# A change to a kernel

A Trainium2 kernel in raw Bass. Each change is traced through the code before it is run; then its result is given, and at the end why.

## The inputs

From the reference program:

~~~python
kernel_name = 'mk_xattn_ffn_d4_seqx_r8_e30cd0'
~~~

The reference program's inputs, by name, type and shape:

~~~text
x: float32 [4, 256, 128]
ctx_1024: float32 [4, 1601, 128]
mask_SxS2_fk1: float32 [256, 1601]
mask_1x1xSxS2_ik0: int32 [1, 1, 256, 1601]
L0_xattn_Wq: float32 [128, 128]
L0_xattn_bq: float32 [128]
L0_xattn_Wk: float32 [128, 128]
L0_xattn_bk: float32 [128]
L0_xattn_Wv: float32 [128, 128]
L0_xattn_bv: float32 [128]
L0_xattn_Wo: float32 [128, 128]
L0_xattn_bo: float32 [128]
L0_ffn_w_gate: float32 [512, 128]
L0_ffn_w_up: float32 [512, 128]
L0_ffn_w_down: float32 [128, 512]
L1_xattn_Wk: float32 [128, 128]
L1_xattn_Wv: float32 [128, 128]
L1_xattn_bv: float32 [128]
L1_xattn_Wq: float32 [128, 128]
L1_xattn_bq: float32 [128]
L1_xattn_Wo: float32 [128, 128]
L1_xattn_bo: float32 [128]
L1_ffn_ln1_w: float32 [128]
L1_ffn_ln1_b: float32 [128]
L1_ffn_w_qkv: float32 [128, 384]
L1_ffn_w_proj: float32 [128, 128]
L1_ffn_ln2_w: float32 [128]
L1_ffn_ln2_b: float32 [128]
L1_ffn_gate_w: float32 [128, 8]
L1_ffn_gate_b: float32 [8]
L1_ffn_w1: float32 [8, 128, 512]
L1_ffn_w2: float32 [8, 512, 128]
L2_xattn_w_q: float32 [128, 1024]
L2_xattn_w_k: float32 [128, 1024]
L2_xattn_w_v: float32 [128, 1024]
L2_xattn_w_o: float32 [1024, 128]
L2_ffn_clip_x: float32 [1]
L2_ffn_clip_down: float32 [1]
L2_ffn_w_gate: float32 [352, 128]
L2_ffn_w_up: float32 [352, 128]
L2_ffn_w_down: float32 [128, 352]
L3_xattn_Wq: float32 [128, 128]
L3_xattn_bq: float32 [128]
L3_xattn_Wk: float32 [128, 128]
L3_xattn_bk: float32 [128]
L3_xattn_Wv: float32 [128, 128]
L3_xattn_bv: float32 [128]
L3_xattn_Wo: float32 [128, 128]
L3_xattn_bo: float32 [128]
L3_ffn_U1: float32 [128, 32]
L3_ffn_V1: float32 [32, 512]
L3_ffn_b1: float32 [512]
L3_ffn_U2: float32 [512, 32]
L3_ffn_V2: float32 [32, 128]
L3_ffn_b2: float32 [128]
~~~

## The kernel

This version passes the check below. Parts that the changes do not touch are left out, as marked.

~~~python
from contextlib import ExitStack
import numpy as np
import concourse.bass as bass
from concourse import mybir
F32 = mybir.dt.float32
BF16 = mybir.dt.bfloat16
I32 = mybir.dt.int32
ALU = mybir.AluOpType
ACT = mybir.ActivationFunctionType
X = mybir.AxisListType.X
P = 128
D = 128
B, S, SC = 4, 256, 1601
TT = B * S // P
KT = (SC + P - 1) // P
SCP = KT * P
HEADS = 16
# ... lines 18 to 24 left out
EXPERTS, HID = 8, 512
# ... lines 26 to 29 left out
def pipelined(eng, total, unroll, lag, step, peel=1):
    for v in range(min(peel, total // unroll)):
        for k in range(unroll):
            step(v, k)
    if total > unroll * peel:
        with eng.Fori(peel, total // unroll) as v:
            for k in range(unroll):
                step(v, k)
    for i in range(total, total + lag):
        step(i // unroll, i % unroll)
class Link:
    def __init__(self, eng, sem, per_step=0):
        self.eng, self.sem, self.per_step = eng, sem, per_step
        self.base, self.n = 0, 0
    def at(self, t):
        self.base, self.n = t * self.per_step, 0
# ... lines 46 to 49 left out
class Core:
    def __init__(self, nc, ctx, inp):
        self.nc, self.ctx, self.inp = nc, ctx, inp
        self.sems = []
        self.x = self.sb(ctx, "x", [P, TT, D], F32)
        self.xn = self.sb(ctx, "xn", [P, TT, D], F32)
        self.xnT = self.sb(ctx, "xnT", [P, B * S], F32)
        self.ctxT = self.sb(ctx, "ctxT", [P, B, SCP], F32)
        self.ident = self.sb(ctx, "ident", [P, P], F32)
        self.identb = self.sb(ctx, "identb", [P, P], BF16)
        self.ones = self.sb(ctx, "ones", [P, P], F32)
        self.eps = self.sb(ctx, "eps", [P, 1], F32)
        self.bank = [ctx.enter_context(nc.psum_tensor(f"bank{i}", [P, 512], F32)) for i in range(4)]
        self.wide = [ctx.enter_context(nc.psum_tensor(f"wide{i}", [P, 1024], F32)) for i in range(2)]
        self.bank += [w[:, 512 * i:512 * (i + 1)] for w in self.wide for i in range(2)]
    def sb(self, ctx, name, shape, dt):
        return ctx.enter_context(self.nc.sbuf_tensor(name, shape, dt))
    def sem(self, name):
        self.sems.append(self.nc.alloc_semaphore(name=name))
        return self.sems[-1]
# ... lines 70 to 75 left out
    loaded, made = core.sem("start_loaded"), core.sem("start_made")
    with nc.Block() as block:
        @block.sync
        def _(sp):
            sp.dma_start(core.x[:, :, :], core.inp["x"].rearrange("(t p) d -> p t d", p=P)).then_inc(loaded, 16)
            sp.dma_start(core.ident[:, :], core.inp["ident"]).then_inc(loaded, 16)
            sp.wait_ge(loaded, 16 * 2)
        @block.vector
        def _(dve):
            dve.memset(core.ones[:, :], 1.0)
            dve.memset(core.eps[:, :], LN_EPS)
            dve.wait_ge(loaded, 16 * 2)
            dve.tensor_copy(core.identb[:, :], core.ident[:, :]).then_inc(made, 1)
            dve.wait_ge(made, 1)
def layernorm_stage(core, name, src, dst, dstT=None, affine=None, loads=(), ahead=()):
    nc = core.nc
    loaded, affine_in = core.sem(name + "_loaded"), core.sem(name + "_affine_in")
    chain, dev_ready, dev_done = core.sem(name + "_chain"), core.sem(name + "_var"), core.sem(name + "_std")
    normed, turned, copied = core.sem(name + "_normed"), core.sem(name + "_turned"), core.sem(name + "_copied")
# ... lines 95 to 101 left out
        block = ctx.enter_context(nc.Block())
        @block.sync
        def _(sp):
            n = 0
            if affine:
                for i in range(2):
                    sp.dma_start(wb[:, i, :], affine[i].partition_broadcast(P)).then_inc(affine_in, 16)
            for tile, dram in loads:
                sp.dma_start(tile, dram).then_inc(loaded, 16)
                n += 1
            for tile, dram, sem in ahead:
                sp.dma_start(tile, dram).then_inc(sem, 16)
            if n:
                sp.wait_ge(loaded, 16 * n)
        @block.scalar
        def _(act):
            act.wait_ge(dev_ready, 1)
            act.activation(std[:, :], var[:, :], ACT.Sqrt).then_inc(dev_done, 1)
            if dstT is not None:
                act.wait_ge(turned, 1)
                act.activation(dstT[:, 0:512], core.bank[0][:, :], ACT.Copy).then_inc(copied, 1)
        @block.tensor
        def _(pe):
            if dstT is not None:
                for t in range(TT):
                    pe.wait_ge(normed, t + 1)
                    ins = pe.transpose(core.bank[t // 4][:, (t % 4) * P:(t % 4 + 1) * P], dst[:, t, :], core.ident[:, :])
                    if t % 4 == 3:
                        ins.then_inc(turned, 1)
# ... lines 131 to 187 left out
        block = ctx.enter_context(nc.Block())
        kbank, vbank, qbank = core.bank[0:2], core.bank[2:4], core.bank[4:6]
        @block.sync
        def _(sp):
            if from_ctx:
                def load(v, k):
                    if isinstance(v, int) and 2 * v + k >= nb:
                        return
                    if not isinstance(v, int) or v > 0:
                        sp.wait_ge(v_ready, ng * (2 * v + k - 1))
                    sp.dma_start(ctxb[:, k, :], core.inp["ctxT"][:, 2 * v + k, :]).then_inc(ctx_in[k], 16)
                pipelined(sp, nb, 2, 0, load)
            for tile, dram in late_loads:
                sp.dma_start(tile, dram).then_inc(late, 16)
            if late_loads:
                sp.wait_ge(late, 16 * len(late_loads))
# ... lines 204 to 312 left out
def attention_stage(core, name, acc, wo, heads, dh, nk, load_operands, dmas, load_values, scores_rhs, lhs, vtile, mask):
    nc = core.nc
    units, kts = B * heads, (nk + P - 1) // P
    tiles = 2 * units
    UN = 8
    RING = UN // 2
    EXP, TURN, RECIP, PV, OUT, ACC = 1, 3, 3, 4, 5, 6
# ... lines 320 to 325 left out
    loaded = [core.sem(f"{name}_loaded{i}") for i in range(RING)]
# ... lines 327 to 330 left out
     acc_done, setup, passed) = (core.sem(f"{name}_{s}") for s in names)
    turned_out = [core.sem(f"{name}_turned_out{i}") for i in range(2)]
    s_bank, t_bank, u_bank, o_bank = core.bank[0:4], core.bank[4:6], core.bank[6], core.bank[7]
    with ExitStack() as ctx:
# ... lines 335 to 342 left out
        block = ctx.enter_context(nc.Block())
        def live(v, k, lag):
            return not isinstance(v, int) or 0 <= UN * v + k - lag < tiles
# ... lines 346 to 353 left out
        def _(sp):
            def step(v, k):
                u = RING * v + k
                if not isinstance(v, int) or v > 0:
                    sp.wait_ge(scores_ready, nch * (2 * u - 6))
                load_operands(sp, *place(u), k, loaded[k])
                if not isinstance(v, int) or v > 0:
                    sp.wait_ge(pv_done, 2 * u - 6)
                load_values(sp, *place(u), k, v_loaded[k])
            pipelined(sp, units, RING, 0, step)
        @block.tensor
        def _(pe):
            def score_chunk(v, k, c):
# ... lines 367 to 372 left out
                at, w = chunks[c]
                pe.matmul(s_bank[c][:, 0:w], lhs(k // 2, k % 2), scores_rhs(k // 2, b, at, w),
                          start=True, stop=True).then_inc(scores_ready, 1)
            def turn_group(v, k, g):
                t = UN * v + k - TURN
                kt, m = groups[g]
                bank, before = turns(v, k, g)
# ... lines 380 to 388 left out
            def value_group(v, k, g):
                t, c = UN * v + k - PV, (k - PV) // 2
                bank, before = turns(v, k - PV + TURN, g)
# ... lines 392 to 450 left out
        def _(dve):
# ... lines 452 to 455 left out
            def maxima(v, k, cs):
                t = UN * v + k
                for c in cs:
                    at, w = chunks[c]
# ... lines 460 to 493 left out
def bias_stage(core, name, acc, bv, wo_t, bo):
    nc = core.nc
    spread, mixed, added = core.sem(name + "_spread"), core.sem(name + "_mixed"), core.sem(name + "_added")
    with ExitStack() as ctx:
        bvb = core.sb(ctx, name + "_bvb", [P, P], F32)
        row = core.sb(ctx, name + "_row", [P, D], F32)
        block = ctx.enter_context(nc.Block())
        @block.tensor
        def _(pe):
            pe.wait_ge(spread, 1)
            pe.matmul(core.bank[0][:, 0:D], bvb[:, :], wo_t, start=True, stop=True).then_inc(mixed, 1)
        @block.vector
        def _(dve):
            dve.tensor_scalar(bvb[:, :], core.ones[:, :], bv, None, ALU.mult).then_inc(spread, 1)
            dve.wait_ge(mixed, 1)
            dve.tensor_tensor(row[:, :], core.bank[0][:, 0:D], bo, ALU.add).then_inc(added, 1)
            dve.wait_ge(added, 1)
            dve.tensor_tensor(acc[:, :, :], acc[:, :, :], row[:, :].unsqueeze(1).broadcast_to([P, TT, D]),
                              ALU.add).then_inc(added, 1)
            dve.wait_ge(added, 2)
def wide_project_stage(core, name, heads, dh, wq_blocks, wk_blocks, bq, scale, wv, qk_parts, v_rows):
# ... lines 515 to 522 left out
    w_in = [core.sem(f"{name}_w_in{i}") for i in range(2)]
# ... lines 524 to 526 left out
    with ExitStack() as ctx:
# ... lines 528 to 533 left out
        block = ctx.enter_context(nc.Block())
# ... lines 535 to 572 left out
        def _(pe):
# ... lines 574 to 592 left out
            def values(v, k):
# ... lines 594 to 596 left out
                for kt in range(KT):
                    for c, (at, w) in enumerate(halves):
# ... lines 599 to 601 left out
                        pe.matmul(vbank[(KT * nh * k + n) % 2][:, 0:w], ctxb[:, k, kt * P:(kt + 1) * P],
                                  wv[:, at:at + w], start=True, stop=True).then_inc(v_ready, 1)
            pipelined(pe, B, 2, 0, values)
        @block.scalar
        def _(act):
            def queries(v, k):
                m = 2 * v + k
                if not isinstance(v, int) or v > 0:
                    act.wait_ge(qk_stored[k], 16 * v)
                for j in range(per):
                    for c in range(2):
                        act.wait_ge(qk_ready, 2 * per * m + 2 * j + c + 1)
                        act.activation(qk[:, k, j, c * 512:(c + 1) * 512], qkbank[c][:, :], ACT.Copy).then_inc(qk_evac, 1)
            over_blocks(act, queries)
# ... lines 616 to 638 left out
def ffn0_stage(core, w):
# ... lines 640 to 644 left out
     added) = (core.sem("ffn0_" + s) for s in names)
    with ExitStack() as ctx:
# ... lines 647 to 664 left out
        block = ctx.enter_context(nc.Block())
        g_bank, u_bank, t_bank, d_bank = core.bank[0:2], core.bank[2:4], core.bank[4:6], core.bank[6:8]
        tb = [t_bank[i][:, :].bitcast(BF16) for i in range(2)]
        def live(v, k, lag):
            return not isinstance(v, int) or 0 <= 2 * v + k - lag < TT
        def early(v, k, lag, n):
            return isinstance(v, int) and 2 * v + k - lag < n
        @block.tensor
        def _(pe):
            pe.wait_ge(wc, 1)
            pe.matmul(g_bank[0][:, 0:3], core.ones[:, :], part[:, :], start=True, stop=True).then_inc(sums_ready, 1)
# ... lines 676 to 680 left out
            def step(v, k):
                t = 2 * v + k
                if live(v, k, 0):
# ... lines 684 to 686 left out
                    pe.matmul(u_bank[k][:, :], xqT[:, bass.ts(t, P)], wq[:, 1, :], start=True, stop=True).then_inc(gu_ready, 1)
                if live(v, k, 1):
# ... lines 689 to 701 left out
                    ins.then_inc(down_ready, 1)
            pipelined(pe, TT, 2, 1, step, peel=2)
        @block.scalar
        def _(act):
# ... lines 706 to 708 left out
            def step(v, k):
                t = 2 * v + k
                if live(v, k, 0):
# ... lines 712 to 714 left out
                    act.activation(gs[:, k, :], g_bank[k][:, :], ACT.Silu, scale=fgu[:, 0, bass.ts(t, 1)]).then_inc(silu_done, 1)
                if live(v, k, 1):
                    j = 1 - k
                    act.wait_ge(h_turned, t)
                    if not early(v, k, 1, 2):
                        act.wait_ge(down_ready, t - 2)
# ... lines 721 to 723 left out
        def _(dve):
# ... lines 725 to 750 left out
            def step(v, k):
                t = 2 * v + k
                if live(v, k, 0):
# ... lines 754 to 762 left out
                    dve.tensor_scalar(hf[:, k:k + 1], ham[:, k:k + 1], mean[:, 2:3], None, ALU.mult)
                    hl(dve.tensor_scalar(hsc[:, k:k + 1], hsc[:, k:k + 1], 127.0, None, ALU.mult))
                    hl(dve.tensor_scalar(hs[:, k, :], hs[:, k, :], hsc[:, k:k + 1], ROUND, ALU.mult, ALU.add))
                    if not early(v, k, 0, 2):
                        dve.wait_ge(h_turned, t - 1)
                    dve.tensor_scalar(hq[:, k, :], hs[:, k, :], ROUND, 127.0, ALU.subtract, ALU.min).then_inc(h_quantized, 1)
                if live(v, k, 1):
                    j = 1 - k
                    dve.wait_ge(down_ready, t)
# ... lines 772 to 848 stand in the diff
            link(dve.tensor_reduce(best[:, :], lg[:, :, :], X, ALU.max))
# ... lines 850 to 872 stand in the diff
             "exp_done", "gu_ready", "silu_done", "gu_read", "down_ready", "scaled", "out_turned", "w_copied", "xq_ready")
    (chain, w_quantized, w_turned, w_ready, col_ready, col_turned, top_ready, top_spread, exp_done, gu_ready,
     silu_done, gu_read, down_ready, scaled, out_turned, w_copied, xq_ready) = (core.sem("ffn2_" + s) for s in names)
    top_done = core.sem("ffn2_top_done")
    N = B * S
    NC = len(FF2_CHUNKS)
    with ExitStack() as ctx:
        sb = lambda n, shape, dt: core.sb(ctx, "ffn2_" + n, shape, dt)
# ... lines 881 to 900 left out
        block = ctx.enter_context(nc.Block())
        bank = core.bank
# ... lines 903 to 908 left out
        def _(pe):
# ... lines 910 to 915 left out
            for r in range(2):
                pe.wait_ge(col_ready, r + 1)
                pe.transpose(bank[7][0:1, 0:P], col[:, :], core.ident[:, :]).then_inc(col_turned, 1)
                pe.wait_ge(top_ready, r + 1)
                pe.matmul(bank[7][:, 128:129], core.ones[0:1, :], top[:, :], start=True, stop=True).then_inc(top_spread, 1)
# ... lines 921 to 932 left out
            for c in range(2):
# ... lines 934 to 936 left out
                ins.then_inc(down_ready, 1)
# ... lines 938 to 944 left out
        def _(act):
# ... lines 946 to 950 left out
            act.activation(gs[0:1, 0, 0:1], core.ones[0:1, 0:1], ACT.Silu).then_inc(w_ready, 1)
# ... lines 952 to 961 left out
        def _(dve):
            link = Link(dve, chain)
# ... lines 964 to 977 left out
            def scale_of(r, data):
# ... lines 979 to 981 left out
                dve.tensor_reduce(top[:, :], bank[7][0:1, 0:P], X, ALU.max).then_inc(top_ready, 1)
# ... lines 983 to 1002 left out
            for c in range(2):
                dve.wait_ge(down_ready, c + 1)
# ... lines 1005 to 1010 left out
def ffn3_stage(core, u1, v1, b1, u2, v2, b2):
    nc = core.nc
    names = ("p_ready", "p_out", "h_ready", "gelu_done", "q_ready", "q_out", "o_ready", "biased", "added", "stored")
    p_ready, p_out, h_ready, gelu_done, q_ready, q_out, o_ready, biased, added, stored = (core.sem("ffn3_" + s) for s in names)
    NC = FF3 // P
    with ExitStack() as ctx:
# ... lines 1017 to 1019 left out
        block = ctx.enter_context(nc.Block())
        bank = core.bank
        half = lambda c: slice(c * 512, (c + 1) * 512)
        @block.tensor
        def _(pe):
            for c in range(2):
                pe.matmul(bank[c][0:RANK, :], u1, core.xnT[:, half(c)], start=True, stop=True).then_inc(p_ready, 1)
            for c in range(2):
                pe.wait_ge(p_out, c + 1)
                for i in range(NC):
                    if c:
                        pe.wait_ge(gelu_done, i + 1)
                    pe.matmul(bank[2 + i][:, :], v1[:, i * P:(i + 1) * P], pT[:, half(c)],
                              start=True, stop=True).then_inc(h_ready, 1)
            for c in range(2):
                pe.wait_ge(gelu_done, NC * (c + 1))
# ... lines 1036 to 1045 left out
        def _(act):
            for c in range(2):
                for i in range(NC):
                    act.wait_ge(h_ready, NC * c + i + 1)
                    act.activation(hT[:, c, i, :], bank[2 + i][:, :], ACT.Gelu_apprx_tanh, bias=b1[:, i:i + 1]).then_inc(gelu_done, 1)
        @block.vector
        def _(dve):
            for c in range(2):
                dve.wait_ge(p_ready, c + 1)
                dve.tensor_copy(pT[:, half(c)], bank[c][0:RANK, :]).then_inc(p_out, 1)
            dve.tensor_tensor(core.x[:, :, :], core.x[:, :, :], b2.unsqueeze(1).broadcast_to([P, TT, D]), ALU.add).then_inc(biased, 1)
            for c in range(2):
                dve.wait_ge(q_ready, c + 1)
                dve.tensor_copy(qT[:, half(c)], bank[c][0:RANK, :]).then_inc(q_out, 1)
            dve.wait_ge(biased, 1)
            for c in range(2):
                dve.wait_ge(o_ready, c + 1)
                dve.tensor_tensor(core.x[:, 4 * c:4 * c + 4, :], core.x[:, 4 * c:4 * c + 4, :],
                                  bank[6 + c][:, :].rearrange("p (t d) -> p t d", d=D), ALU.add).then_inc(added, 1)
        @block.sync
        def _(sp):
            out = core.inp["out"].rearrange("(t p) d -> p t d", p=P)
            for c in range(2):
                sp.wait_ge(added, c + 1)
                sp.dma_start(out[:, 4 * c:4 * c + 4, :], core.x[:, 4 * c:4 * c + 4, :]).then_inc(stored, 16)
            sp.wait_ge(stored, 32)
def quad_attention_stage(core, name, acc, wot, load_operands, load_values, ks, qx, vs, mask, maskT):
    nc = core.nc
    UNITS, QUADS = B * HEADS, B * HEADS // 4
    RING, PRT, V_RING = 6, 6, 3
    TURN = 3
    half = (SC + 1) // 2
    PIECES = [(qt, at, min(half, SC - at)) for qt in range(2) for at in (0, half)]
    GROUPS = [(kt, min(2, KT - kt)) for kt in range(0, KT, 2)]
# ... lines 1080 to 1084 left out
     recip_done, normed, mixed, mixed_out, out_ready, added, setup) = (core.sem(f"{name}_{s}") for s in names)
    loaded = [core.sem(f"{name}_loaded{i}") for i in range(RING)]
# ... lines 1087 to 1089 left out
    with ExitStack() as ctx:
# ... lines 1091 to 1101 left out
        block = ctx.enter_context(nc.Block())
# ... lines 1103 to 1120 left out
        def _(sp):
            for u in range(UNITS):
                b, h = u // HEADS, u % HEADS
                if u >= RING:
                    sp.wait_ge(turned, NG * (u - RING + 1))
                load_operands(sp, b, h, u % RING, loaded[u % RING])
                if u % 4 == 0:
                    q = u // 4
                    if q >= V_RING:
                        sp.wait_ge(pv_done, q - V_RING + 1)
                    load_values(sp, b, h, q % V_RING, v_loaded[q % V_RING])
        @block.tensor
        def _(pe):
            def bank_free(s, item):
                if at_slot[s, item] < 3:
                    return
                t, before = slots[at_slot[s, item] - 3]
# ... lines 1138 to 1145 left out
            def score_piece(s, n):
# ... lines 1147 to 1152 left out
                qt, at, w = PIECES[n]
# ... lines 1154 to 1158 left out
            def turned_group(s, g):
# ... lines 1160 to 1167 left out
                for j in range(m):
                    at, keys = (kt + j) * P, min(P, SC - (kt + j) * P)
# ... lines 1170 to 1246 left out
        def _(act):
# ... lines 1248 to 1261 left out
            for s in range(LAST):
                for g in range(NG):
# ... lines 1264 to 1270 left out
                    if g == 3 and pair_rows(s) is not None:
                        p = pair_rows(s)
                        at = 2 * p % RING
# ... lines 1274 to 1345 left out
def row_quad_stage(core, name, acc, wot, load_operands, load_values, ks, qs, vs, mask):
    nc = core.nc
    UNITS, QUADS = B * HEADS, B * HEADS // 4
    RING, PRT, V_RING = 4, 6, 3
    half = (SC + 1) // 2
    PIECES = [(qt, at, min(half, SC - at)) for qt in range(2) for at in (0, half)]
    GROUPS = [[(qt, kt) for kt in range(g, g + 4)] for qt in range(2) for g in range(0, KT - 1, 4)] + [[(0, KT - 1), (1, KT - 1)]]
# ... lines 1353 to 1358 left out
     normed, mixed, mixed_out, out_ready, added, setup) = (core.sem(f"{name}_{s}") for s in names)
    loaded = [core.sem(f"{name}_loaded{i}") for i in range(RING)]
    v_loaded = [core.sem(f"{name}_v_loaded{i}") for i in range(V_RING)]
    S_WIDE, BANKS, U_BANK = core.wide, core.bank[0:3], core.bank[3]
    def live(s, lag):
        return 0 <= s - lag < UNITS
# ... lines 1365 to 1399 left out
        block = ctx.enter_context(nc.Block())
        @block.sync
        def _(sp):
            for u in range(UNITS):
                b, h = u // HEADS, u % HEADS
                if u >= RING:
                    sp.wait_ge(scored, 4 * (u - RING) + 4)
                load_operands(sp, b, h, u % RING, loaded[u % RING])
                if u % 4 == 0:
                    q = u // 4
                    if q >= V_RING:
                        sp.wait_ge(pv_done, q - V_RING + 1)
                    load_values(sp, b, h, q % V_RING, v_loaded[q % V_RING])
# ... lines 1413 to 1606 left out
def project_stage(core, name, w, bias, scale, src, src_in, ck, k_rows, q_rows, v_rows, row=None, mask_work=()):
# ... lines 1608 to 1629 left out
        block = ctx.enter_context(nc.Block())
# ... lines 1631 to 1704 left out
        def _(pool):
            for c in range(2):
                pool.wait_ge(qpart2, c + 1)
                pool.tensor_tensor(half(qp[:, 2, :], c), half(qf, c), half(qp[:, 1, :], c), ALU.subtract).then_inc(qpart3, 1)
            for n in range(total):
                pool.wait_ge(part2, n + 1)
                pool.tensor_tensor(part(n, 2), left(n), part(n, 1), ALU.subtract).then_inc(part3, 1)
# ... lines 1712 to 1755 left out
def masked_head_layer(core, name, ln, acc, replaced):
    nc, inp = core.nc, core.inp
# ... lines 1758 to 1760 left out
    STACK, RING, V_RING, LAST_ROW = 72, 6 if replaced else 4, 3, MAX_ROW + 6
    half = (SC + 1) // 2
    with ExitStack() as ctx:
        sb = lambda n, shape, dt=F32: core.sb(ctx, f"{name}_{n}", shape, dt)
# ... lines 1765 to 1797 left out
                def step(dve):
                    if first:
                        dve.wait_ge(mask_in, 16 * sum(sem is mask_in for _, _, sem in ahead))
                    return change(dve, out[:, at:at + size], given[:, at:at + size])
# ... lines 1802 to 1825 left out
def self_attention_layer(core, name, acc, qkv_w, zeros, wot):
    nc = core.nc
    UNITS, PAIRS, QUADS = B * HEADS, B * HEADS // 2, B * HEADS // 4
    PER_BATCH, KTS = HEADS // 2, S // P
    STACK, ROWS_AT, TURN, PV, OUT = 72, 2, 3, 6, 7
# ... lines 1831 to 1836 left out
    with ExitStack() as ctx:
# ... lines 1838 to 1850 left out
        loaded = [core.sem(f"{name}_loaded{i}") for i in range(PER_BATCH)]
# ... lines 1852 to 1862 left out
        block = ctx.enter_context(nc.Block())
# ... lines 1864 to 1872 left out
        def _(sp):
            for i in range(PER_BATCH):
                for h in (2 * i, 2 * i + 1):
                    keys = k_parts[0, h, :, :, :].rearrange("i d c -> (i d) c").unsqueeze(0).broadcast_to([3, 24, B * S])
                    sp.dma_start(ks[0:STACK, h, :], keys).then_inc(loaded[i], 16)
                    sp.dma_start(qx[0:STACK, h, :], q_stack[h, :, :, :, :].rearrange("j i d c -> (j i d) c")).then_inc(loaded[i], 16)
                if i == 0:
                    sp.dma_start(vs[:, :, :], v_rows[0, :, :, :]).then_inc(v_loaded, 16)
            sp.wait_ge(v_loaded, 16)
# ... lines 1882 to 2012 left out
        def _(dve):
            dve.memset(U_BANK[:, 0:S], 0.0).then_inc(setup, 1)
            for t in range(LAST):
# ... lines 2016 to 2022 left out
                if batch_at(t, 9) is not None:
                    b = batch_at(t, 9)
                    tiles = acc[:, 2 * b:2 * b + 2, :]
# ... lines 2026 to 2058 left out
def pair_layer(core, name, acc, wq, wk, wv, wo):
    nc = core.nc
    DH, GROUPS = 64, B * HEADS // 2
    STEPS, SPARE = 2 * GROUPS, KT * P - SC
    RING = core.bank[0:3]
    U_BANK, S_WIDE = core.bank[3], core.wide
    SLOTS = ("T0", "T1", "X0", "T2", "T3", "X1", "O", "T4", "T5", "X2", "T6", "X3")
# ... lines 2066 to 2070 left out
    def has(s, k):
        kind = SLOTS[k][0]
# ... lines 2073 to 2084 left out
    PIECES = [(0, 1024), (1024, SC - 1024)]
    def score_count(s, p, h):
        return 4 * s + 2 * p + h + 1
    with ExitStack() as ctx:
# ... lines 2089 to 2094 left out
        zeros = core.sb(ctx, name + "_zeros", [P, 1024], F32)
# ... lines 2096 to 2099 left out
        block = ctx.enter_context(nc.Block())
# ... lines 2101 to 2103 left out
        def flat(g):
            return sc[:, g % 2, :, :].rearrange("p h c -> p (h c)")
        @block.tensor
        def _(pe):
            def bank_free(s, k):
                before, j = s, k
                while True:
                    before, j = (before, j - 3) if j >= 3 else (before - 1, j + len(SLOTS) - 3)
# ... lines 2112 to 2121 left out
            def scores(s, p):
# ... lines 2123 to 2126 left out
                at, width = PIECES[p]
# ... lines 2128 to 2137 left out
            def turn(s, k, i):
                t = s - 1
                bank_free(s, k)
                if i == 0:
                    pe.wait_ge(cleared, 1)
                    pe.wait_ge(exp_done, 2 * t + 1)
                if i == 3:
                    pe.wait_ge(exp_done, 2 * t + 2)
                for j in range(4 * i, min(4 * i + 4, 2 * KT)):
                    ins = pe.transpose(RING[k % 3][:, (j % 4) * P:(j % 4 + 1) * P], flat(t)[:, j * P:(j + 1) * P],
                                       core.ident[:, :])
                ins.then_inc(item_ready, 1)
# ... lines 2150 to 2165 left out
            def emit(s, k):
                if not has(s, k):
                    return
                kind, i = SLOTS[k][0], int(SLOTS[k][1:] or 0)
# ... lines 2170 to 2209 left out
        def take(eng, copy, scaled, s, k, freed):
            if not has(s, k):
                return
            kind, i = SLOTS[k][0], int(SLOTS[k][1:] or 0)
# ... lines 2214 to 2229 left out
        def _(act):
            copy = lambda out, src: act.activation(out, src, ACT.Copy)
            for s in range(-2, STEPS + 2):
                for k in (0, 1, 2, 3, 4, 7, 8, 10):
                    take(act, copy, None, s, k, freed_by_act)
                if 0 <= s < STEPS:
                    act.wait_ge(max_ready, s + 1)
                    for h in range(2):
                        if h == 0 and s >= 4:
                            act.wait_ge(recip_done, s - 3)
                        act.activation(sc[:, s % 2, h, 0:SC], sc[:, s % 2, h, 0:SC], ACT.Exp, bias=nmx[:, s % 2, h:h + 1],
                                       scale=1.0, accum_out=tot[:, s % 4, h:h + 1]).then_inc(exp_done, 1)
        @block.vector
        def _(dve):
# ... lines 2244 to 2247 left out
            def drain(s, p):
                at, w = PIECES[p]
                for h in range(2):
# ... lines 2251 to 2253 left out
                    dve.tensor_tensor_reduce(sc[:, s % 2, h, at:at + w], S_WIDE[h][:, 0:w], zeros[:, 0:w], 1.0, LOWEST,
                                             ALU.add, ALU.max, mx[:, s % 2, h, p:p + 1]).then_inc(drained, 1)
            for s in range(-2, STEPS + 2):
# ... lines 2257 to 2276 left out
                if 0 <= s < STEPS:
                    drain(s, 1)
                    dve.wait_ge(drained, score_count(s, 1, 1))
                    dve.tensor_reduce(nmx[:, s % 2, :], mx[:, s % 2, :, :], X, ALU.max, negate=True).then_inc(max_ready, 1)
# ... lines 2281 to 2287 left out
        def _(dve):
            dve.memset(tile, 0.0).then_inc(done, 1)
            dve.wait_ge(done, 1)
def build(nc, inp):
    with ExitStack() as top:
        core = Core(nc, top, inp)
# ... lines 2294 to 2301 left out
        with ExitStack() as ctx:
            sb = lambda n, shape, dt=F32: core.sb(ctx, n, shape, dt)
            wv, wot, cols, bo = sb("a1_wv", [P, D]), sb("a1_wot", [P, 1, D]), sb("a1_cols", [P, 2]), sb("a1_bo", [P, D])
            zeros = sb("a1_zeros", [P, 512])
# ... lines 2306 to 2313 left out
        with ExitStack() as ctx:
            sb = lambda n, shape, dt=F32: core.sb(ctx, n, shape, dt)
            y = sb("f1_y", [P, TT, D])
            layernorm_stage(core, "ln1f", core.x, y)
            with ExitStack() as inner:
                sbi = lambda n, shape, dt=F32: core.sb(inner, n, shape, dt)
                w, wot, zeros = sbi("m1_w", [P, 3, D]), sbi("m1_wot", [P, D]), sbi("m1_zeros", [P, 512])
                layernorm_stage(core, "ln1s", y, core.xn, core.xnT, affine=(inp["ln1_w"], inp["ln1_b"]), loads=[
                    (w[:, :, :], inp["m1_w"]), (wot[:, :], inp["m1_wot"])])
# ... lines 2323 to 2332 stand in the diff
            wq, wk, wv = (sb("a2_" + n, [P, HEADS * 64]) for n in ("wq", "wk", "wv"))
            wo = sb("a2_wo", [P, HEADS // 2, D])
            layernorm_stage(core, "ln2a", core.x, core.xn, core.xnT, loads=[
                (wq[:, :], inp["a2_wq"]), (wk[:, :], inp["a2_wk"]), (wv[:, :], inp["a2_wv"]), (wo[:, :, :], inp["a2_wo"])])
            pair_layer(core, "a2", core.x, wq, wk, wv, wo)
        core.end_layer()
        with ExitStack() as ctx:
            sb = lambda n, shape, dt=F32: core.sb(ctx, n, shape, dt)
# ... lines 2341 to 2356 left out
            ffn3_stage(core, u1[:, :], v1[:, :], b1, u2, v2[:, :], b2[:, :])
def lay_out(inputs):
    g = {k: np.asarray(v) for k, v in inputs.items()}
    a = {"x": g["x"].reshape(B * S, D), "ident": np.eye(P, dtype=np.float32)}
    ctxT = np.zeros((P, B, SCP), np.float32)
    ctxT[:, :, :SC] = g["ctx_1024"].transpose(2, 0, 1)
    a["ctxT"] = ctxT
    a["mask0"] = g["mask_SxS2_fk1"]
    a["mask3"] = g["mask_1x1xSxS2_ik0"].reshape(S, SC)
# ... lines 2366 to 2371 stand in the diff
        a[n + "_cols"] = np.stack([g[pre + k] for k in ("bq", "bk", "bv")], 1)
        a[n + "_bo"] = g[pre + "bo"]
    a["f0_w"] = np.stack([g["L0_ffn_w_gate"].T, g["L0_ffn_w_up"].T,
                          g["L0_ffn_w_down"].T.reshape(4, P, D).transpose(1, 0, 2).reshape(P, FF0)], 1)
    a["a1_wq"], a["a1_wk"], a["a1_wv"] = g["L1_xattn_Wq"].T, g["L1_xattn_Wk"], g["L1_xattn_Wv"].T
    a["a1_wot"], a["a1_bo"] = g["L1_xattn_Wo"].T, g["L1_xattn_bo"]
    a["a1_cols"] = np.stack([g["L1_xattn_bq"], g["L1_xattn_bv"]], 1)
    a["m1_w"] = g["L1_ffn_w_qkv"].reshape(D, 3, D)
    a["m1_wot"] = g["L1_ffn_w_proj"]
# ... lines 2381 to 2402 left out
def kernel(**inputs):
# ... lines 2404 to 2407 left out
    inp = {n: nc.dram_tensor("in_" + n, a.shape, mybir.dt.from_np(a.dtype), kind="ExternalInput").ap()
           for n, a in arrays.items()}
    inp["out"] = nc.dram_tensor("out_x", (B * S, D), F32, kind="ExternalOutput").ap()
# ... lines 2411 to 2413 left out
~~~

## The check

Each version is built for the chip and then run in the instruction-level simulator with its race detector on. The run must end, and the outputs must be finite and agree with the reference within bounds. A version can fail by a data race, a semaphore race, a deadlock, NaN or inf, wrong values, a read of memory that it has not written, or a refusal by the build. The simulator fills memory that was never written with NaN and refuses most reads of bytes that still belong to an earlier tile. The race detector takes semaphore waits and drains, with what follows from them, as order. Queue order serves between TensorE's matmuls and transposes, except in the row-tile case below; on another engine it does not order a compute instruction's write after an earlier compute instruction's read, whatever the distance. It also counts as data races, when nothing orders them, two engines on one PSUM bank and 32-partition quadrant, reads included; two matmuls from different row tiles of one tiling mode into one bank and quadrant; and two Pool instructions in which different Q7 cores both read or both write the same 16 partitions, the cores being counted from each operand's start partition. A wait on an engine's compute instruction covers its earlier compute instructions. Most reads of SBUF or PSUM bytes last written under another tensor's name are refused, padding included.

## Change 1, to the kernel above

~~~diff
--- before.py
+++ after.py
@@ -772,77 +772,131 @@
                     tile = core.x[:, t - 1, :]
                     dve.scalar_tensor_tensor(tile, d_bank[j][:, 0:D], hf[:, j:j + 1], tile, ALU.mult, ALU.add).then_inc(added, 1)
             pipelined(dve, TT, 2, 1, step, peel=2)
-def moe_stage(core, y, zT, w1, w2, gw, gb, rank):
+def routed_moe_stage(core, y, z, w1, w2s, w_in, gw, gb, rank, upper, steps):
     nc = core.nc
+    SLOTS, RING = TT + EXPERTS - 1, 4
+    GROUPS = [(0, 1), (1, 3), (3, 7), (7, SLOTS)]
+    sorted_in = nc.dram_tensor("moe_sorted_in", (SLOTS * P, D), F32, kind="Internal").ap()
+    sorted_out = nc.dram_tensor("moe_sorted_out", (SLOTS * P, D), F32, kind="Internal").ap()
     gc = core.sem("moe_chain")
-    names = ("logits_ready", "up_ready", "gelu_done", "down_ready", "added")
-    logits_ready, up_ready, gelu_done, down_ready, added = (core.sem("moe_" + s) for s in names)
-    w_in = [core.sem(f"moe_w_in{i}") for i in range(2)]
-    steps = 2 * EXPERTS
+    names = ("logits_ready", "picked", "counted", "ranks_ready", "count_ready", "placed", "slots_ready", "scattered",
+             "turned", "turned_in", "up_ready", "gelu_done", "down_ready", "drained", "stored", "summed", "blank", "filled")
+    (logits_ready, picked, counted, ranks_ready, count_ready, placed, slots_ready, scattered, turned, turned_in, up_ready,
+     gelu_done, down_ready, drained, stored, summed, blank, filled) = (core.sem("moe_" + s) for s in names)
+    loaded = [core.sem(f"moe_loaded{i}") for i in range(len(GROUPS))]
+    up_in = [core.sem(f"moe_up_in{i}") for i in range(RING)]
+    gathered = [core.sem(f"moe_gathered{i}") for i in range(2)]
+    group_of = [i for i, (a, b) in enumerate(GROUPS) for _ in range(a, b)]
     with ExitStack() as ctx:
-        w1b = core.sb(ctx, "moe_w1b", [P, 2, HID], F32)
-        w2b = core.sb(ctx, "moe_w2b", [P, 2, 4, D], F32)
-        hid = core.sb(ctx, "moe_hid", [P, 2, 4, 512], F32)
-        lg = core.sb(ctx, "moe_lg", [P, TT, EXPERTS], F32)
-        best = core.sb(ctx, "moe_best", [P, TT], F32)
-        pick = core.sb(ctx, "moe_pick", [P, TT, EXPERTS], F32)
+        sb = lambda n, shape, dt=F32: core.sb(ctx, "moe_" + n, shape, dt)
+        lg, pick, best = sb("lg", [P, TT, EXPERTS]), sb("pick", [P, TT, EXPERTS]), sb("best", [P, TT])
+        local = sb("local", [P, EXPERTS])
+        over, tiles = sb("over", [P, EXPERTS, EXPERTS]), sb("tiles", [P, EXPERTS])
+        before, base, after = sb("before", [P, EXPERTS, EXPERTS]), sb("base", [P, EXPERTS]), sb("after", [P, EXPERTS])
+        at, row, row_i = sb("at", [P, TT, EXPERTS]), sb("row", [P, TT]), sb("row_i", [P, TT], mybir.dt.uint32)
+        passed, which = sb("passed", [P, SLOTS, EXPERTS]), sb("which", [P, SLOTS])
+        which_i = sb("which_i", [P, SLOTS], I32)
+        slots_in, xT = sb("slots_in", [P, SLOTS, D]), sb("xT", [P, 2, P])
+        hid, out = sb("hid", [P, 2, 4, P]), sb("out", [P, SLOTS, D])
+        zeros = sb("zeros", [P, D])
+        got, w1b = sb("got", [P, TT, D]), sb("w1b", [P, RING, HID])
         block = ctx.enter_context(nc.Block())
-        up_bank, down_bank, g_bank = core.bank[0:4], core.bank[4:6], core.bank[6]
-        def live(v, k, lag):
-            return not isinstance(v, int) or 0 <= 4 * v + k - lag < steps
-        def early(v, k, lag, n):
-            return isinstance(v, int) and 4 * v + k - lag < n
+        g_bank, up_bank, t_bank, d_bank = core.bank[0], core.bank[1:3], core.bank[3:5], core.bank[5:7]
+        n_bank = core.bank[7]
         @block.sync
         def _(sp):
-            def step(v, k):
-                e = 2 * v + k
-                if not isinstance(v, int) or v > 0:
-                    sp.wait_ge(down_ready, 2 * (e - 1))
-                sp.dma_start(w1b[:, k, :], w1[e]).then_inc(w_in[k], 16)
-                sp.dma_start(w2b[:, k, :, :], w2[e]).then_inc(w_in[k], 16)
-            pipelined(sp, EXPERTS, 2, 0, step)
+            def load_up(s):
+                e = sp.value_load(which_i[0:1, s:s + 1], min_val=0, max_val=EXPERTS - 1)
+                sp.dma_start(w1b[:, s % RING, :], w1[bass.ds(e, 1), :, :].rearrange("o p h -> (o p) h")).then_inc(up_in[s % RING], 16)
+            sp.wait_ge(blank, 1)
+            sp.dma_start(sorted_in.rearrange("(s p) d -> p s d", p=P),
+                         zeros[:, :].unsqueeze(1).broadcast_to([P, SLOTS, D])).then_inc(filled, 16)
+            sp.wait_ge(slots_ready, 1)
+            for s in range(RING):
+                load_up(s)
+            sp.wait_ge(scattered, 16 * TT)
+            for i, (a, b) in enumerate(GROUPS):
+                sp.dma_start(slots_in[:, a:b, :], sorted_in[a * P:b * P, :].rearrange("(s p) d -> p s d", p=P)).then_inc(loaded[i], 16)
+            for s in range(SLOTS):
+                if s + RING < SLOTS:
+                    sp.wait_ge(up_ready, s + 1)
+                    load_up(s + RING)
+                sp.wait_ge(drained, s + 1)
+                sp.dma_start(sorted_out[s * P:(s + 1) * P, :], out[:, s, :]).then_inc(stored, 16)
+        @block.gpsimd
+        def _(pool):
+            pool.memset(zeros[:, :], 0.0).then_inc(blank, 1)
+            pool.wait_ge(placed, 1)
+            pool.wait_ge(filled, 16)
+            for t in range(TT):
+                pool.indirect_dma_start(sorted_in[:, :], bass.IndirectOffsetOnAxis(ap=row_i[:, t:t + 1], axis=0), z[:, t, :],
+                                        None).then_inc(scattered, 16)
+            pool.wait_ge(stored, 16 * SLOTS)
+            for t in range(TT):
+                pool.indirect_dma_start(got[:, t, :], None, sorted_out[:, :],
+                                        bass.IndirectOffsetOnAxis(ap=row_i[:, t:t + 1], axis=0)).then_inc(gathered[t // 4], 16)
         @block.tensor
         def _(pe):
             for t in range(TT):
-                ins = pe.matmul(g_bank[:, t * EXPERTS:(t + 1) * EXPERTS], zT[:, t * P:(t + 1) * P], gw,
-                                start=True, stop=True)
+                ins = pe.matmul(g_bank[:, t * EXPERTS:(t + 1) * EXPERTS], core.xnT[:, t * P:(t + 1) * P], gw, start=True, stop=True)
             ins.then_inc(logits_ready, 1)
-            def step(v, k):
-                i = 4 * v + k
-                if live(v, k, 0):
-                    if k % 2 == 0:
-                        pe.wait_ge(w_in[k // 2], 32 * (v + 1))
-                    for c in range(4):
-                        if not early(v, k, 0, 1):
-                            pe.wait_ge(gelu_done, 4 * (i - 1) + c + 1)
-                        pe.matmul(up_bank[c][:, :], w1b[:, k // 2, c * P:(c + 1) * P],
-                                  zT[:, (k % 2) * 512:(k % 2 + 1) * 512], start=True, stop=True).then_inc(up_ready, 1)
-                if live(v, k, 1):
-                    j = (k - 1) % 4
-                    pe.wait_ge(gelu_done, 4 * i)
-                    if not early(v, k, 1, 2):
-                        pe.wait_ge(added, 4 * (i - 2))
-                    for q in range(4):
-                        for c in range(4):
-                            ins = pe.matmul(down_bank[j % 2][:, q * D:(q + 1) * D], hid[:, j % 2, c, q * P:(q + 1) * P],
-                                            w2b[:, j // 2, c, :], start=(c == 0), stop=(c == 3))
-                    ins.then_inc(down_ready, 1)
-            pipelined(pe, steps, 4, 1, step)
+            flat = lg[:, :, :].rearrange("p t e -> p (t e)")
+            pe.wait_ge(picked, 1)
+            pe.matmul(g_bank[:, 0:TT * EXPERTS], upper, flat, start=True, stop=False)
+            for t in range(TT - 1):
+                m = TT - 1 - t
+                ins = pe.matmul(g_bank[:, (t + 1) * EXPERTS:TT * EXPERTS].rearrange("p (t e) -> p t e", e=EXPERTS), core.ones[:, :],
+                                lg[:, t, :].unsqueeze(1).broadcast_to([P, m, EXPERTS]), start=False, stop=t == TT - 2)
+            ins.then_inc(ranks_ready, 1)
+            pe.wait_ge(counted, 1)
+            pe.matmul(n_bank[:, 0:EXPERTS], core.ones[:, :], local[:, :], start=True, stop=True).then_inc(count_ready, 1)
+            pe.wait_ge(slots_ready, 1)
+            pe.wait_ge(w_in, 16)
+            def turn(s):
+                pe.wait_ge(loaded[group_of[s]], 16)
+                if s >= 2:
+                    pe.wait_ge(turned_in, s - 1)
+                pe.transpose(t_bank[s % 2][:, 0:P], slots_in[:, s, :], core.ident[:, :]).then_inc(turned, 1)
+            def up(s):
+                pe.wait_ge(turned_in, s + 1)
+                pe.wait_ge(up_in[s % RING], 16 * (s // RING + 1))
+                if s >= 2:
+                    pe.wait_ge(gelu_done, s - 1)
+                for c in range(4):
+                    ins = pe.matmul(up_bank[s % 2][:, c * P:(c + 1) * P], w1b[:, s % RING, c * P:(c + 1) * P], xT[:, s % 2, :],
+                                    start=True, stop=True)
+                ins.then_inc(up_ready, 1)
+            def down(s, e):
+                pe.wait_ge(gelu_done, s + 1)
+                if s >= 2:
+                    pe.wait_ge(drained, s - 1)
+                for c in range(4):
+                    ins = pe.matmul(d_bank[s % 2][:, 0:D], hid[:, s % 2, c, :], w2s[:, bass.ds(e * HID + c * D, D)],
+                                    start=(c == 0), stop=(c == 3))
+                ins.then_inc(down_ready, 1)
+            expert = {}
+            for s in range(SLOTS + 2):
+                if s < SLOTS:
+                    expert[s] = pe.value_load(which_i[0:1, s:s + 1], min_val=0, max_val=EXPERTS - 1)
+                    turn(s)
+                if 1 <= s <= SLOTS:
+                    up(s - 1)
+                if s >= 2:
+                    down(s - 2, expert[s - 2])
         @block.scalar
         def _(act):
-            def step(v, k):
-                i = 4 * v + k
-                for c in range(4):
-                    act.wait_ge(up_ready, 4 * i + c + 1)
-                    if c == 0 and not early(v, k, 0, 2):
-                        act.wait_ge(down_ready, i - 1)
-                    act.activation(hid[:, k % 2, c, :], up_bank[c][:, :], ACT.Gelu_apprx_tanh).then_inc(gelu_done, 1)
-            pipelined(act, steps, 4, 0, step)
+            for s in range(SLOTS):
+                act.wait_ge(up_ready, s + 1)
+                if s >= 2:
+                    act.wait_ge(down_ready, s - 1)
+                act.activation(hid[:, s % 2, :, :], up_bank[s % 2][:, :].rearrange("p (c t) -> p c t", c=4),
+                               ACT.Gelu_apprx_tanh).then_inc(gelu_done, 1)
         @block.vector
         def _(dve):
             link = Link(dve, gc)
             wide = lambda a: a.unsqueeze(1).broadcast_to([P, TT, EXPERTS])
             each = lambda a: a.unsqueeze(2).broadcast_to([P, TT, EXPERTS])
+            square = [P, EXPERTS, EXPERTS]
             dve.wait_ge(logits_ready, 1)
             link(dve.tensor_tensor(lg[:, :, :], g_bank[:, 0:TT * EXPERTS].rearrange("p (t e) -> p t e", e=EXPERTS),
                                    wide(gb), ALU.add))
@@ -850,23 +904,47 @@
             link(dve.tensor_tensor(pick[:, :, :], lg[:, :, :], each(best[:, :]), ALU.is_equal))
             link(dve.tensor_tensor(pick[:, :, :], pick[:, :, :], wide(rank), ALU.mult))
             link(dve.tensor_reduce(best[:, :], pick[:, :, :], X, ALU.max))
-            link(dve.tensor_tensor(lg[:, :, :], pick[:, :, :], each(best[:, :]), ALU.is_equal))
-            def step(v, k):
-                if live(v, k, 1):
-                    i = 4 * v + k
-                    j = (k - 1) % 4
-                    e = 2 * v + (k - 1) // 2
-                    dve.wait_ge(down_ready, i)
-                    for q in range(4):
-                        t = 4 * (j % 2) + q
-                        tile = y[:, t, :]
-                        if not early(v, k, 1, 2):
-                            dve.wait_ge(added, 4 * (i - 3) + q + 1)
-                        dve.scalar_tensor_tensor(tile, down_bank[j % 2][:, q * D:(q + 1) * D], lg[:, t, bass.ts(e, 1)],
-                                                 tile, ALU.mult, ALU.add).then_inc(added, 1)
-            pipelined(dve, steps, 4, 1, step)
-            dve.wait_ge(added, 4 * steps)
-            link(dve.tensor_tensor(core.x[:, :, :], core.x[:, :, :], y[:, :, :], ALU.add))
+            dve.tensor_tensor(lg[:, :, :], pick[:, :, :], each(best[:, :]), ALU.is_equal).then_inc(picked, 1)
+            dve.wait_ge(picked, 1)
+            dve.tensor_reduce(local[:, :], lg[:, :, :].rearrange("p t e -> p e t"), X, ALU.add).then_inc(counted, 1)
+            dve.wait_ge(count_ready, 1)
+            link(dve.tensor_tensor(over[:, :, :], n_bank[:, 0:EXPERTS].unsqueeze(2).broadcast_to(square),
+                                   steps[:, 0:EXPERTS].unsqueeze(1).broadcast_to(square), ALU.is_gt))
+            link(dve.tensor_reduce(tiles[:, :], over[:, :, :], X, ALU.add))
+            link(dve.tensor_tensor(before[:, :, :], tiles[:, :].unsqueeze(1).broadcast_to(square),
+                                   steps[:, 16 + SLOTS:16 + SLOTS + EXPERTS * EXPERTS].rearrange("p (a b) -> p a b", b=EXPERTS),
+                                   ALU.mult))
+            link(dve.tensor_reduce(base[:, :], before[:, :, :], X, ALU.add))
+            dve.wait_ge(ranks_ready, 1)
+            link(dve.scalar_tensor_tensor(at[:, :, :], wide(base[:, :]), float(P),
+                                          g_bank[:, 0:TT * EXPERTS].rearrange("p (t e) -> p t e", e=EXPERTS), ALU.mult, ALU.add))
+            link(dve.tensor_tensor(at[:, :, :], at[:, :, :], lg[:, :, :], ALU.mult))
+            link(dve.tensor_reduce(row[:, :], at[:, :, :], X, ALU.add))
+            dve.tensor_copy(row_i[:, :], row[:, :]).then_inc(placed, 1)
+            link(dve.tensor_tensor(after[:, :], base[:, :], tiles[:, :], ALU.add))
+            link(dve.tensor_tensor(passed[:, :, :], after[:, :].unsqueeze(1).broadcast_to([P, SLOTS, EXPERTS]),
+                                   steps[:, 16:16 + SLOTS].unsqueeze(2).broadcast_to([P, SLOTS, EXPERTS]), ALU.is_le))
+            link(dve.tensor_reduce(which[:, :], passed[:, :, :], X, ALU.add))
+            link(dve.tensor_scalar(which[:, :], which[:, :], float(EXPERTS - 1), None, ALU.min))
+            dve.tensor_copy(which_i[:, :], which[:, :]).then_inc(slots_ready, 1)
+            dve.tensor_tensor(core.x[:, :, :], core.x[:, :, :], y[:, :, :], ALU.add).then_inc(summed, 1)
+            def take_turned(s):
+                dve.wait_ge(turned, s + 1)
+                if s >= 2:
+                    dve.wait_ge(up_ready, s - 1)
+                dve.tensor_copy(xT[:, s % 2, :], t_bank[s % 2][:, 0:P]).then_inc(turned_in, 1)
+            for s in range(SLOTS + 2):
+                if s < SLOTS:
+                    take_turned(s)
+                if s >= 2:
+                    dve.wait_ge(down_ready, s - 1)
+                    dve.tensor_copy(out[:, s - 2, :], d_bank[s % 2][:, 0:D]).then_inc(drained, 1)
+            dve.wait_ge(summed, 1)
+            for i in range(2):
+                tiles_i = core.x[:, 4 * i:4 * i + 4, :]
+                dve.wait_ge(gathered[i], 16 * 4)
+                dve.tensor_tensor(tiles_i, tiles_i, got[:, 4 * i:4 * i + 4, :], ALU.add).then_inc(summed, 1)
+            dve.wait_ge(summed, 3)
 def ffn2_stage(core, w_gu, w_down, clips):
     nc = core.nc
     names = ("chain", "w_quantized", "w_turned", "w_ready", "col_ready", "col_turned", "top_ready", "top_spread",
@@ -2323,10 +2401,15 @@
                 zero_mask_stage(core, "m1_zeroed", zeros[:, :])
                 self_attention_layer(core, "m1", y, w, zeros, wot[:, :])
             gw, gb, rank = sb("e1_gw", [P, EXPERTS]), sb("e1_gb", [P, EXPERTS]), sb("e1_rank", [P, EXPERTS])
+            upper, steps = sb("e1_upper", [P, P]), sb("e1_steps", [P, 16 + TT + EXPERTS - 1 + EXPERTS * EXPERTS])
+            w2s, w_in = sb("e1_w2", [P, EXPERTS * HID]), core.sem("e1_w_in")
             layernorm_stage(core, "ln1e", y, core.xn, core.xnT, affine=(inp["ln2_w"], inp["ln2_b"]), loads=[
                 (gw[:, :], inp["e1_gw"]), (gb[:, :], inp["e1_gb"].partition_broadcast(P)),
-                (rank[:, :], inp["rank"].partition_broadcast(P))])
-            moe_stage(core, y, core.xnT, inp["e1_w1"], inp["e1_w2"], gw[:, :], gb[:, :], rank[:, :])
+                (rank[:, :], inp["rank"].partition_broadcast(P)), (upper[:, :], inp["upper"]),
+                (steps[:, :], inp["steps"].partition_broadcast(P))], ahead=[
+                (w2s[:, :].rearrange("p (e h) -> p e h", e=EXPERTS), inp["e1_w2"].rearrange("e p c d -> p e (c d)"), w_in)])
+            routed_moe_stage(core, y, core.xn, inp["e1_w1"], w2s[:, :], w_in, gw[:, :], gb[:, :], rank[:, :], upper[:, :],
+                             steps[:, :])
         core.end_layer()
         with ExitStack() as ctx:
             sb = lambda n, shape, dt=F32: core.sb(ctx, n, shape, dt)
@@ -2366,6 +2449,9 @@
     a["mask3T"] = np.ones((SCP, S), g["mask_1x1xSxS2_ik0"].dtype)
     a["mask3T"][:SC] = a["mask3"].T
     a["rank"] = np.arange(EXPERTS, 0, -1).astype(np.float32)
+    a["upper"] = np.triu(np.ones((P, P), np.float32), 1)
+    a["steps"] = np.concatenate([np.arange(16) * P, np.arange(TT + EXPERTS - 1),
+                                 np.tril(np.ones((EXPERTS, EXPERTS)), -1).reshape(-1)]).astype(np.float32)
     for n, pre in (("a0", "L0_xattn_"), ("a3", "L3_xattn_")):
         a[n + "_w"] = np.stack([g[pre + k].T for k in ("Wq", "Wk", "Wv")], 1)
         a[n + "_wot"] = g[pre + "Wo"].T
~~~

### Trace

1. The diff, hunk by hunk.
 - `moe_stage` becomes `routed_moe_stage`: `SLOTS = 8 + 8 - 1 = 15`, `RING = 4`, groups (0,1), (1,3), (3,7), (7,15). It adds DRAM tensors `sorted_in` and `sorted_out` of [1920, 128], about 29 semaphores and new SBUF tiles. Banks: 0 logits and ranks, 1-2 up, 3-4 transposes, 5-6 down, 7 counts.
 - SP: zero fill, weight loads indexed by `value_load`, slot loads, result stores. Pool: memset, eight scatters, eight gathers.
 - PE: rank and count matmuls, then a turn/up/down pipeline over 15 slots. ACT: one Gelu per slot.
 - DVE: slot arithmetic, copies, final sums.
 - `build`: `upper`, `steps`, `w2s`, `w_in`; `w2s` arrives through `ahead`.
 - `lay_out`: `upper` and `steps`.

2. Constants. `steps` holds 16 + 15 + 64 = 95 numbers, and the tile has 16 + 8 + 8 - 1 + 64 = 95. The slices `0:8`, `16:31` and `31:95` pick multiples of 128, slot numbers and the strict lower triangle. The shapes agree.

3. Do ranks come out right? `triu(...,1)` gives upper[k, m] = 1 for k < m, so the first matmul counts earlier partitions of the same tile. For t = 0 the ones matmul adds tile 0's totals to tiles 1..7 (m = 7); for t = 6 it adds to tile 7 (m = 1, `stop` true). Tile 7 therefore gets totals 0..6. The first matmul has `start=True` over all 64 columns; the rest have `start=False` on a subset. By the Trainium skill's PSUM page, a flagless matmul adds where the bit is set, and the first matmul set those columns.

4. Bank 0 between engines: PE logits, DVE read after `logits_ready`, PE ranks after `picked`, DVE read after `ranks_ready`. The `picked` instruction follows the logits read on DVE and depends on it through `link`. Bank 7 is written once and read after `count_ready`. No overlap there.

5. Slot arithmetic. `over[e,k]` is count[e] > 128k for k = 0..7, so `tiles` is the ceiling of count/128, up to 8. `before[a,b]` = tiles[b] for b < a; its sum is `base`. The largest sum of tiles with 1024 tokens and 8 experts is 15, so no row exceeds 1919. `at` = 128·base + rank, masked by the one-hot `lg`; `best` on distinct ranks breaks ties. The row is an exact fp32 integer below 2^24, copied to uint32. `which[s]` counts experts with base + tiles <= s, clipped to 7, thus the owner of slot s; spare slots take expert 7.

6. DVE hazards on its own queue. Intermediates between these steps go through `link`, whose body is left out; as its argument is issued before the call, its ordering must follow that instruction. `picked` is waited on by DVE itself before `local`. `at` and `which` are rewritten only by instructions reading the same elements. `scalar_tensor_tensor` has one PSUM input, `g_bank`, and an SBUF one; `over` likewise. This meets the one-PSUM-input rule.

7. Fill and scatter. Pool memsets `zeros` (`blank`), SP waits on it and fills, Pool waits `filled` 16 and `placed` 1, then scatters. The Trainium skill's DMA page says two DMAs are not ordered by their queue, hence the question whether the eight scatters collide. Each row holds (expert, rank) and is distinct across all tokens, so the bytes are disjoint; the page's unique-index warning is met too. If a detector charged each scatter with all of `sorted_in`, they would conflict; the printed lines do not settle that, but the actual rows differ. SP waits 128 on `scattered`, the full sum of eight, before any slot load, so partial counts cannot mislead. Offsets are in SBUF and issue is from gpsimd, the engine for indirect DMA.

8. Unwritten bytes. Every row of `sorted_in` is filled before scattering, so spare rows are zero; Gelu of zero gives zero. All 15 slots of `out` are stored, and Pool waits 240 before gathering. `got` is written in full by eight gathers, four per `gathered` semaphore, and DVE waits 64 on each. `z` is `core.xn`, written by the layernorm in the preceding block; `core.xnT` is the transpose of that same data.

9. `up_in` ring. Load s+4 shares a semaphore with load s. SP waits `up_ready` s+1 first, and `up(s)` waited `16 * (s // 4 + 1)`. For s = 10, load 14 goes to ring 2 after loads 2, 6, 10 and completes at 64; `up(14)` waits 16·4 = 64. Only one load per ring slot is in flight, and w1b is overwritten only after its reader finished.

10. PE, DVE and ACT by hand. Iteration 0: turn 0 waits `loaded[0]`; DVE copies to xT[0]. Iteration 1: turn 1, `up(0)` waits `turned_in` 1. Iteration 2: turn 2 waits `turned_in` 1, up 1, down 0 waits `gelu_done` 1. DVE at iteration 2 copies slot 2 after `up_ready` 1, then drains slot 0 after `down_ready` 1, reading d_bank[0], the bank down 0 wrote.
 Iteration 7: turn 7 waits `turned_in` 6 (slot 5's copy); up 6 waits `turned_in` 7 and `gelu_done` 5; down 5 waits `gelu_done` 6 and `drained` 4 (slot 3, same bank). DVE copy 7 waits `up_ready` 6 (slot 5, same xT half). ACT slot 7 waits `down_ready` 6 (slot 5, same hid half). Each wait names the last user two slots back.
 Iteration 16: down 14; DVE drains 14 after `down_ready` 15.

11. Is there a cycle through SP? At s, SP waits `up_ready` s+1, loads s+4, then waits `drained` s+1. Slot s+4's up therefore needs `drained` up to s. Down s-1 occurs in PE iteration s+1, while up s+4 occurs in iteration s+5. DVE's drain of s-1 is in its iteration s+1, needing turned s+2, available. SP loads all groups before this loop, so `turn` never depends on stores. Pool's scatter precedes its `stored` wait. No cycle is found.

12. Register-indexed operands. SP and PE both wait `slots_ready` before `value_load` of `which_i[0:1, s:s+1]`, which DVE wrote. PE keeps `expert[s]` for two iterations, at most three live. `e * 512 + c * 128` reaches 3968, plus 128 equals 4096, the width of `w2s`. `w1[bass.ds(e,1)]` is [128, 512], as `w1b` takes. How `value_load` allocates registers is not printed; 15 loads per engine are issued.

13. `w2s`. The source `e p c d -> p e (c d)` puts chunk c of expert e at e·512 + c·128, matching the old `w2b[:, k, c, :]`. The load is in flight past the layernorm; PE waits `w_in` 16 before the first `down`. Only PE reads `w2s`, so that suffices.

14. Result. Formerly y accumulated the selected expert's output and x += y. Now `core.x += y` (`summed` 1), then `got` is added by halves after waiting 1, with a final wait of 3. Expert weight is 1 in both. The sums agree up to rounding.

15. Space: growth is around 30 KiB per partition (w2s 16, slots_in and out 7.5 each, w1b 8, got 4, against old hid 16, w1b 4 and w2b 4), with core tensors near 41 KiB and y at 4 KiB. It is far under 208 KiB.

16. Weighing. No fault was traced. The riskiest new access is the set of eight scatters into `sorted_in`; it closes on disjoint rows and `sp.wait_ge(scattered, 16 * TT)`. Residual risk lies in how the detector treats indirect destinations and in register-indexed operands. The forecast is a pass.

Verdict before the run: it passes the check (chance of passing: 80 in 100).

### Result

The version passed the check. It also gave the right result on a Trainium2 chip.

## Why change 1 passed

A near version produced NaN or inf:

~~~text
NonfiniteError: moe_sorted_in has 16256 nan elements, 99.21875%
~~~

From that version to this one:

~~~diff
--- before.py
+++ after.py
@@ -781,7 +781,7 @@
     gc = core.sem("moe_chain")
     names = ("logits_ready", "picked", "counted", "ranks_ready", "count_ready", "placed", "slots_ready", "scattered",
-             "turned", "turned_in", "up_ready", "gelu_done", "down_ready", "drained", "stored", "summed")
+             "turned", "turned_in", "up_ready", "gelu_done", "down_ready", "drained", "stored", "summed", "blank", "filled")
     (logits_ready, picked, counted, ranks_ready, count_ready, placed, slots_ready, scattered, turned, turned_in, up_ready,
-     gelu_done, down_ready, drained, stored, summed) = (core.sem("moe_" + s) for s in names)
+     gelu_done, down_ready, drained, stored, summed, blank, filled) = (core.sem("moe_" + s) for s in names)
     loaded = [core.sem(f"moe_loaded{i}") for i in range(len(GROUPS))]
     up_in = [core.sem(f"moe_up_in{i}") for i in range(RING)]
@@ -799,4 +799,5 @@
         slots_in, xT = sb("slots_in", [P, SLOTS, D]), sb("xT", [P, 2, P])
         hid, out = sb("hid", [P, 2, 4, P]), sb("out", [P, SLOTS, D])
+        zeros = sb("zeros", [P, D])
         got, w1b = sb("got", [P, TT, D]), sb("w1b", [P, RING, HID])
         block = ctx.enter_context(nc.Block())
@@ -808,4 +809,7 @@
                 e = sp.value_load(which_i[0:1, s:s + 1], min_val=0, max_val=EXPERTS - 1)
                 sp.dma_start(w1b[:, s % RING, :], w1[bass.ds(e, 1), :, :].rearrange("o p h -> (o p) h")).then_inc(up_in[s % RING], 16)
+            sp.wait_ge(blank, 1)
+            sp.dma_start(sorted_in.rearrange("(s p) d -> p s d", p=P),
+                         zeros[:, :].unsqueeze(1).broadcast_to([P, SLOTS, D])).then_inc(filled, 16)
             sp.wait_ge(slots_ready, 1)
             for s in range(RING):
@@ -822,5 +826,7 @@
         @block.gpsimd
         def _(pool):
+            pool.memset(zeros[:, :], 0.0).then_inc(blank, 1)
             pool.wait_ge(placed, 1)
+            pool.wait_ge(filled, 16)
             for t in range(TT):
                 pool.indirect_dma_start(sorted_in[:, :], bass.IndirectOffsetOnAxis(ap=row_i[:, t:t + 1], axis=0), z[:, t, :],
~~~

The version could most easily have broken on slot rows that no token fills. The scatters write 1024 token rows into `sorted_in`, which has 1920, so 896 rows get no token, yet SP loads every slot. The added `sp.dma_start(sorted_in.rearrange(...), zeros...)` writes all 1920 rows first. `pool.wait_ge(filled, 16)` stands before the scatters, so the fill cannot land on a token row, and `sp.wait_ge(blank, 1)` puts the memset before the fill.

The near version lacks the fill. Its message counts 16256 NaN elements at 99.21875%, which makes 16384 in all: one 128 by 128 slot, with 127 rows NaN and one row written. The message names the tensor but no instruction. The reader is likely the load of group `(0, 1)`, the only load of a single slot, with one token sent to the first expert that got any.

The deciding rule is the check's own: never-written memory holds NaN. That the fill, issued on SP, and the scatters, issued on Pool, need a semaphore between them comes from the DMA skill page, which says that the ordering a kernel author has is the completion semaphore. The slot loads and the gathers follow full-count waits, `sp.wait_ge(scattered, 16 * TT)` and `pool.wait_ge(stored, 16 * SLOTS)`.

The trace in hindsight. The forecast was right. Step 8 decided it: every row is filled before scattering, which is what the near version lacks. Step 7 gives the matching order through `blank` and `filled`.

Step 15 is off in two figures. For "core tensors near 41 KiB", the printed tensors add to 40196 bytes, about 39.25 KiB. The growth, given as "around 30 KiB", is 27540 bytes by the diff, about 26.9 KiB, and the parts that the step lists come to only 19 KiB. The margin stands.

The pass settles step 7's doubt about how the detector treats the eight scatters, and step 12's about `value_load` registers. Step 6 rested on the left-out body of `link`. Step 16 ranked the scatters as the riskiest access, while the near fault was in the unfilled rows of step 8.

To carry over. When tokens are scattered into a padded DRAM buffer that is later loaded in whole tiles, check that every padding row is written before the loads and, where that fill covers token rows too, that a semaphore orders it before the scatters.
